# A change to a kernel

A Trainium2 kernel in raw Bass. Each change is traced through the code before it is run; then its result is given, and at the end why.

## The inputs

From the reference program:

~~~python
kernel_name = 'mk_metaformer_d2_conv_nchw128_67af74'
~~~

The reference program's inputs, by name, type and shape:

~~~text
x: float32 [4, 128, 128, 128]
L0_conv_w_off: float32 [18, 128, 3, 3]
L0_conv_w_conv: float32 [128, 128, 3, 3]
L0_ffn_router_w: float32 [128, 8]
L0_ffn_router_b: float32 [8]
L0_ffn_expert_w: float32 [8, 128, 128]
L0_ffn_expert_b: float32 [8, 128]
L1_conv_alphas: float32 [128, 128]
L1_conv_betas: float32 [128, 128]
L1_ffn_gate_w: float32 [64, 128]
L1_ffn_gate_b: float32 [64]
L1_ffn_weight1: float32 [64, 129, 512]
L1_ffn_weight2: float32 [64, 513, 128]
~~~

## The kernel

This version passes the check below. Parts that the changes do not touch are left out, as marked.

~~~python
from contextlib import ExitStack
import numpy as np
import concourse.bass as bass
from concourse import mybir
F32 = mybir.dt.float32
BF16 = mybir.dt.bfloat16
I32 = mybir.dt.int32
U32 = mybir.dt.uint32
ALU = mybir.AluOpType
ACT = mybir.ActivationFunctionType
AX = mybir.AxisListType
B, C, H, W = 4, 128, 128, 128
NG = B * H // 4
GI = H // 4
# ... lines 15 to 21 left out
    def wait_ge(self, sem, value):
        if value > 0 and self.seen.get(sem.num, 0) < value:
            self.seen[sem.num] = value
            self.e.wait_ge(sem, value)
def retire(nc, sems):
    with nc.Block() as block:
        @block.gpsimd
        def _(e):
            for s in sems:
                e.sem_clear(s)
def setup_phase(nc, ctx, ins, k, xtp):
    sem = lambda n: ctx.enter_context(nc.semaphore("s_" + n))
    zeroed, filled, loaded, w_in, border, summed, centred = (
        sem(n) for n in ("zeroed", "filled", "loaded", "w_in", "border", "summed", "centred"))
    T = ctx.enter_context(nc.psum_tensor("s_t", [128, 162], F32))
    with nc.Block() as block:
        @block.vector
        def _(e):
            e.memset(k["zero"][:, :], 0.0).then_inc(zeroed, 1)
            e.memset(k["mhalf"][:, :], -0.5)
            e.memset(k["ones"][:, :], 1.0).then_inc(filled, 1)
            e.wait_ge(summed, 1)
            e.scalar_tensor_tensor(out=k["wof"][:, :], in0=T[:, :], scalar=-1.0 / 128, in1=k["wraw"][:, :],
                                   op0=ALU.mult, op1=ALU.add).then_inc(centred, 1)
            e.wait_ge(centred, 1)
        @block.tensor
        def _(e):
            e.wait_ge(filled, 1)
# ... lines 50 to 52 left out
        def _(e):
# ... lines 54 to 57 left out
            e.dma_start(k["cx"][:, :, :], ins["cx"][:, :, :]).then_inc(loaded, 16)
            e.dma_start(k["cy"][:, :, :], ins["cy"][:, :, :]).then_inc(loaded, 16)
# ... lines 60 to 67 left out
                e.dma_start(g[:, 131 * 128:136 * 128], k["zero"][:, 0:640]).then_inc(border, 16)
            e.wait_ge(loaded, 80)
            e.wait_ge(w_in, 16)
            e.wait_ge(border, 16 * 4 * B)
# ... lines 72 to 83 stand in the diff
    b, q = divmod(G, GI)
    return range(b * NCB + 4 * q, b * NCB + (4 * q + 4 if q < GI - 1 else NCB))
def tap_rows(n):
    c = centre(n)[1]
    return max(0, 1 - c), min(3, H + 1 - c)
def products(n, odd):
    return n // 2 if odd else (n + 1) // 2
def runs(first, count, ring):
    out = []
    while count:
        m = min(count, ring - first % ring)
        out.append((first, first % ring, m))
        first, count = first + m, count - m
    return out
def last_centre(G):
    b, q = divmod(G, GI)
    return b * NCB + 4 * q + 5
def order_a():
# ... lines 102 to 154 left out
            put(t0 + 19, "x1_out", s - 1)
    out = []
    windows = 0
# ... lines 158 to 164 stand in the diff
        out += at.get(slot, ())
    return out
def phase_a(nc, ctx, ins, k, xtp, offd, x1d):
    S = lambda name, shape, dt=F32: ctx.enter_context(nc.sbuf_tensor(name, shape, dt))
    xin = S("a_xin", [128, NX, 512])
    st = S("a_st", [128, 2, 4, 6]); mv = S("a_mv", [128, 2, 4, 2]); rs = S("a_rs", [128, 2, 8])
    tn = S("a_tn", [128, NTN, 4, 128])
    yr = S("a_yr", [128, NYR * 162 + 216])
# ... lines 173 to 182 stand in the diff
    TK = P("a_tk", [128, 4, 128])
    YO = P("a_yo", [128, 512])
    YB = [P("a_yb0", [128, 2, 162]), YO[:, 0:324].rearrange("p (r f) -> p r f", r=2)]
    OF = YO[:, 324:396].rearrange("p (r f) -> p r f", r=4)
    SB = P("a_sb", [128, 4, 512])
# ... lines 188 to 192 left out
    turned, convolved, shifted, sampled, conv_out = (
        sem(n) for n in ("turned", "convolved", "shifted", "sampled", "conv_out"))
    normed, y_ready, on_ready, bent, sr_ready = (sem(n) for n in ("normed", "y_ready", "on_ready", "bent", "sr_ready"))
    filled, bn_done, mv_ready, reached, clipped, weighed_dve, turned_s, x1_ready = (
        sem(n) for n in ("filled", "bn_done", "mv_ready", "reached", "clipped", "weighed_dve", "turned_s", "x1_ready"))
    rs_step, z_step, oc_ready, hats_ready, weighed_pool = (
        sem(n) for n in ("rs_step", "z_step", "oc_ready", "hats_ready", "weighed_pool"))
    x_in = [sem(f"x_in{i}") for i in range(NX)]
    tn_out = [sem(f"tn_out{i}") for i in range(NTN)]
    on_out = [sem(f"on_out{i}") for i in range(2)]
    x1_out = [sem(f"x1_out{i}") for i in range(2)]
# ... lines 204 to 215 stand in the diff
        z_count[G] = total
    def tensor(e):
        w = Once(e)
        for o in order:
            if o[0] == "turn":
                G = o[1]
                w.wait_ge(x_in[G % NX], 16 * (G // NX + 1))
                w.wait_ge(mv_ready, G)
                w.wait_ge(normed, 2 * G)
                for r in range(4):
                    t = e.transpose(TK[:, r, :], xin[:, G % NX, r * 128:(r + 1) * 128], k["ident"][:, :])
                t.then_inc(turned, 1)
            elif o[0] == "conv":
                _, G, h = o
# ... lines 230 to 232 left out
                for r in range(2):
                    t = e.matmul(YB[h][:, r, :], xin[:, G % NX, (2 * h + r) * 128:(2 * h + r + 1) * 128],
                                 k["wof"][:, :], start=True, stop=True)
                t.then_inc(convolved, 1)
            elif o[0] == "shift":
# ... lines 238 to 240 left out
                w.wait_ge(y_ready, 4 * min(G + 2, NG))
                for kx in range(3):
                    t = e.matmul(OF[:, :, :], k["shift"][:, kx, :], zz[:, G % 2, :, kx, :], start=(kx == 0),
# ... lines 244 to 262 stand in the diff
                w.wait_ge(x1_ready, G)
                w.wait_ge(sr_ready, last_centre(G) + 1)
                kr, kx = divmod(t_, 3)
                a = 4 * G % NSR * 1152
                rows = sr[:, a:a + 4 * 1152].rearrange("p (r t x) -> p r t x", r=4, t=9)
                t = e.matmul(OB[:, :].rearrange("p (r x) -> p r x", r=4), k["wcv"][:, 3 * (2 - kr) + kx, :],
                             rows[:, :, t_, :], start=(t_ == 0), stop=(t_ == 8))
                if t_ == 8:
                    t.then_inc(conv_out, 1)
    def scalar(e):
        w = Once(e)
        for o in order:
            if o[0] == "norm":
                _, G, h = o
# ... lines 277 to 294 left out
            elif o[0] == "y_out":
                _, G, h = o
                b, q = divmod(G, GI)
                for r in (2 * h, 2 * h + 1):
                    y = 4 * q + r
                    k0, k1 = max(0, 1 - y), min(3, H + 1 - y)
# ... lines 301 to 303 left out
                    for first, slot, m in runs(b * H + y - 1 + k0, k1 - k0, NYR):
                        kr = first - (b * H + y - 1)
                        d = slot * 162 + kr * 54
                        a = e.activation(yr[:, d:d + 216 * m].rearrange("p (k f) -> p k f", f=216)[:, :, 0:54],
                                         YB[r // 2][:, r % 2, 54 * kr:54 * (kr + m)].rearrange(
                                             "p (k f) -> p k f", f=54),
                                         ACT.Identity, bias=k["zero"][:, 0:1], scale=rs[:, G % 2, 4 + r:5 + r])
                    a.then_inc(y_ready, 1)
            elif o[0] == "offs":
# ... lines 313 to 317 left out
                e.copy(on[:, G % 2, :, :], OF[:, :, :]).then_inc(on_ready, 1)
            elif o[0] == "bend":
                G = o[1]
                v = hh[:, G % 2, 0:len(chunk(G))].rearrange("p c t i -> p (c t i)")
# ... lines 322 to 337 stand in the diff
        e.memset(oc[:, :], 0.0)
        e.memset(sx[:, :, :, :], 0.0).then_inc(filled, 1)
        for o in order:
            if o[0] == "stats":
                G = o[1]
                w.wait_ge(turned, G + 1)
                w.wait_ge(rs_step, 4 * (G - 1))
                for i in range(4):
                    e.bn_stats(st[:, G % 2, i, :], TK[:, i, :]).then_inc(bn_done, 1)
                for i in range(4):
                    w.wait_ge(bn_done, 4 * G + i + 1)
                    a = e.bn_aggr(mv[:, G % 2, i, :], st[:, G % 2, i, :])
                a.then_inc(mv_ready, 1)
# ... lines 351 to 356 left out
            elif o[0] == "clip":
                G = o[1]
                v = hh[:, G % 2, 0:len(chunk(G))].rearrange("p c t i -> p (c t i)")
                w.wait_ge(bent, G + 1)
                e.tensor_scalar(v, v, 1.0, 1.0, ALU.min, ALU.subtract).then_inc(clipped, 1)
            elif o[0] == "prod" and o[1] % 2 == 0:
                n = o[1]
                b, c = centre(n)
                G = b * GI + min((c + 1) // 4, GI - 1)
# ... lines 366 to 382 stand in the diff
                w.wait_ge(x1_out[G % 2], 16 * (G // 2))
                e.tensor_tensor(xo[:, G % 2, :], OB[:, :], xin[:, G % NX, :], ALU.add).then_inc(x1_ready, 1)
    def gpsimd(e):
        w = Once(e)
        for o in order:
            if o[0] == "scale":
                G = o[1]
                i = G % 2
                w.wait_ge(mv_ready, G + 1)
                w.wait_ge(normed, 2 * G - 2)
                w.wait_ge(y_ready, 4 * (G - 1))
                e.tensor_scalar(rs[:, i, 0:4], mv[:, i, :, 1], 1e-6, None, ALU.add).then_inc(rs_step, 1)
                w.wait_ge(rs_step, 4 * G + 1)
                e.tensor_tensor(rs[:, i, 4:8], rs[:, i, 0:4], k["mhalf"][:, 0:4], ALU.pow).then_inc(rs_step, 1)
                w.wait_ge(rs_step, 4 * G + 2)
                e.tensor_tensor(rs[:, i, 0:4], rs[:, i, 4:8], mv[:, i, :, 0], ALU.mult).then_inc(rs_step, 1)
                w.wait_ge(rs_step, 4 * G + 3)
                e.tensor_scalar(rs[:, i, 0:4], rs[:, i, 0:4], -1.0, 0.0, ALU.mult, ALU.add).then_inc(rs_step, 1)
            elif o[0] == "prod" and o[1] % 2 == 1:
                n = o[1]
                b, c = centre(n)
                G = b * GI + min((c + 1) // 4, GI - 1)
# ... lines 405 to 413 stand in the diff
                q = G % GI
                v = yr[:, 4 * G % NYR * 162:(4 * G % NYR + 4) * 162].rearrange("p (r k f) -> p r k f", r=4, k=3)
                z = zz[:, G % 2, :, :, :].rearrange("p r k f -> p r (k f)")
# ... lines 417 to 419 left out
                if q < GI - 1:
                    e.tensor_tensor(z, v[:, :, 0, :], v[:, :, 1, :], ALU.add).then_inc(z_step, 1)
                else:
                    e.tensor_tensor(z[:, 0:3], v[:, 0:3, 0, :], v[:, 0:3, 1, :], ALU.add).then_inc(z_step, 1)
# ... lines 424 to 426 left out
                e.tensor_tensor(z[:, r0:4], z[:, r0:4], v[:, r0:4, 2, :], ALU.add).then_inc(z_step, 1)
            elif o[0] == "hats":
                G = o[1]
                cs = chunk(G)
                w.wait_ge(filled, 1)
# ... lines 432 to 434 left out
                    w.wait_ge(weighed_pool, products(chunk(G - 1)[0], 1))
                for first, slot, m in runs(cs[0], len(cs), NOC):
                    i = first - cs[0]
# ... lines 438 to 446 stand in the diff
                b, q = divmod(G, GI)
                w.wait_ge(filled, 1)
                w.wait_ge(on_ready, G + 1)
# ... lines 450 to 452 left out
                if n0 % NOC + 6 <= NOC:
                    d = n0 % NOC * 18 + 12
                    f = e.tensor_copy(
                        bass.AP(oc[:, :].tensor, oc[:, d:d + 1].offset,
                                [list(oc[:, :].ap[0]), [18, 4], [12, 3], [1, 6]]), v)
                else:
                    for kn in range(3):
                        for first, slot, m in runs(n0 + kn, 4, NOC):
                            r = first - n0 - kn
# ... lines 462 to 466 left out
    def sync(e):
        w = Once(e)
        for o in order:
            if o[0] == "load":
                G = o[1]
                b, q = divmod(G, GI)
                w.wait_ge(x1_ready, G + 1 - NX)
# ... lines 474 to 493 stand in the diff
                w.wait_ge(x1_ready, G + 1)
                e.dma_start(x1d[b * 128:(b + 1) * 128, 4 * q * W:4 * q * W + 512],
                            xo[:, G % 2, :]).then_inc(x1_out[G % 2], 16)
# ... lines 497 to 508 left out
def far_flag(nc, ctx, k):
    S = lambda name, shape, dt=F32: ctx.enter_context(nc.sbuf_tensor(name, shape, dt))
# ... lines 511 to 513 left out
    with nc.Block() as block:
        @block.vector
        def _(e):
# ... lines 517 to 530 left out
        def _(e):
# ... lines 532 to 535 left out
        def _(e):
            e.wait_ge(flagged, 1)
        @block.gpsimd
        def _(e):
            e.wait_ge(flagged, 1)
        @block.sync
        def _(e):
            e.wait_ge(flagged, 1)
def far_rows(nc, ins, k, xtp, offd, x1d):
    with ExitStack() as ctx:
        S = lambda name, shape, dt=F32: ctx.enter_context(nc.sbuf_tensor(name, shape, dt))
# ... lines 547 to 555 left out
        with nc.Block() as block:
            @block.sync
            def _(e):
# ... lines 559 to 561 left out
            def _(e):
# ... lines 563 to 565 left out
            def _(e):
                e.wait_ge(started, 16)
            @block.scalar
            def _(e):
                e.wait_ge(started, 16)
            @block.gpsimd
            def _(e):
# ... lines 573 to 578 left out
        def row(b, y):
            with nc.Block() as block:
                @block.sync
                def _(e):
                    e.dma_start(orow[:, :], offd[:, bass.ds(b * (H * 18) + y * 18, 18)]).then_inc(off_in, 16)
                    e.dma_start(xr[:, :], ins["x"][bass.ds(b * 128, 128), bass.ds(y * W, W)]).then_inc(x_in, 16)
                    e.wait_ge(added, 1)
                    e.dma_start(x1d[bass.ds(b * 128, 128), bass.ds(y * W, W)], xo[:, :]).then_inc(row_out, 16)
# ... lines 587 to 590 left out
                def _(e):
# ... lines 592 to 602 left out
                def _(e):
# ... lines 604 to 608 left out
                def _(e):
# ... lines 610 to 623 left out
                    e.tensor_scalar(fr[:, 0], fr[:, 1], -1.0, 1.0, ALU.mult, ALU.add).then_inc(stepped, 1)
                    e.tensor_tensor(ps[:, :, :], fl[:, :, :], ct[:, :, :], ALU.add).then_inc(stepped, 1)
# ... lines 626 to 631 left out
                    e.scalar_tensor_tensor(out=xf[:, 0, :], in0=ps[:, :, 0], scalar=float(PC), in1=ps[:, :, 1],
                                           op0=ALU.mult, op1=ALU.add).then_inc(stepped, 1)
                    e.wait_ge(stepped, 11)
                    e.tensor_scalar(xf[:, 0, :], xf[:, 0, :], bb[:, 0:1], None, ALU.add).then_inc(stepped, 1)
                    e.wait_ge(stepped, 12)
                    for j, o in ((1, 1), (2, PC), (3, PC + 1)):
                        e.tensor_scalar(xf[:, j, :], xf[:, 0, :], float(o), None, ALU.add).then_inc(stepped, 1)
# ... lines 639 to 643 left out
                    e.tensor_scalar(ct[:, :, 0:1], ct[:, :, 0:1], 1.0, None, ALU.add).then_inc(stepped, 1)
# ... lines 645 to 647 left out
                    for t_ in range(9):
                        e.tensor_scalar(g[:, t_, 0, :], g[:, t_, 0, :], wt[:, 0, t_:t_ + 1], None,
                                        ALU.mult).then_inc(summed, 1)
                        for j in range(1, 4):
                            e.wait_ge(summed, 4 * t_ + j)
                            e.scalar_tensor_tensor(out=g[:, t_, 0, :], in0=g[:, t_, j, :],
                                                   scalar=wt[:, j, t_:t_ + 1], in1=g[:, t_, 0, :],
                                                   op0=ALU.mult, op1=ALU.add).then_inc(summed, 1)
                    e.wait_ge(convolved, 1)
                    e.wait_ge(x_in, 16)
                    e.tensor_tensor(xo[:, :], PO[:, 0:128], xr[:, :], ALU.add).then_inc(added, 1)
                @block.gpsimd
                def _(e):
# ... lines 661 to 672 left out
            with nc.Block() as block:
                @block.gpsimd
                def _(e):
# ... lines 676 to 678 left out
        with nc.Fori(0, B) as b:
            with nc.Block() as block:
                @block.vector
                def _(e):
# ... lines 683 to 685 left out
            with nc.Block() as block:
                @block.vector
                def _(e):
# ... lines 689 to 709 left out
    for G in range(NG):
# ... lines 711 to 727 left out
def phase_bc(nc, ctx, ins, k, x1d, x2d, x3d, pd):
    S = lambda name, shape, dt=F32: ctx.enter_context(nc.sbuf_tensor(name, shape, dt))
# ... lines 730 to 749 left out
    sem = lambda n: ctx.enter_context(nc.semaphore("b_" + n))
# ... lines 751 to 778 left out
    def tensor(e):
# ... lines 780 to 788 left out
        for o in order:
# ... lines 790 to 804 left out
            elif stage == "turn_scale":
                w.wait_ge(scaled, G + 7)
                e.matmul(X[:, 0:4], rev[:, :], rs[:, u, 0:4], start=True, stop=True).then_inc(scale_turned, 1)
# ... lines 808 to 842 left out
    def scalar(e):
        w = Once(e)
        w.wait_ge(const_in, 16 * 4)
        for o in order:
# ... lines 847 to 852 left out
            elif stage == "turn_p":
# ... lines 854 to 856 left out
                e.copy(pT[:, G % NPT, :], X[0:64, 0:128]).then_inc(x_free, 1)
            elif stage == "turn_scale":
                w.wait_ge(scale_turned, G + 1)
                e.copy(rsr[:, G, :], X[:, 0:4]).then_inc(x_free, 1)
            elif stage == "turn2":
# ... lines 862 to 864 left out
                e.copy(xa[:, G % 3], T2[:, :, :]).then_inc(xa_ready, 1)
            elif stage == "place":
# ... lines 867 to 869 left out
                e.copy(xf[:, unit[G], :, 127:0:-1], xn[:, u, :, 1:128]).then_inc(placed, 1)
# ... lines 871 to 878 left out
            elif stage == "turn3":
                w.wait_ge(turned3, G + 1)
                w.wait_ge(gated, G - 1)
                e.copy(tnT3[:, u, :], T3[:, :]).then_inc(tnT3_ready, 1)
# ... lines 883 to 893 left out
    def vector(e):
# ... lines 895 to 906 left out
        e.scalar_tensor_tensor(out=gw[:, :, :], in0=X[:, 136:392].rearrange("p (a b) -> p a b", a=2),
                               scalar=-1.0 / 128, in1=gw[:, :, :], op0=ALU.mult, op1=ALU.add).then_inc(centred, 1)
# ... lines 909 to 913 left out
        for stage, G in order:
# ... lines 915 to 924 left out
            elif stage == "weights":
# ... lines 926 to 959 left out
                if G < NG:
                    w.wait_ge(w_step, 4 * G + 1)
                    e.tensor_reduce(sm[:, u, :], pm[:, u], AX.X, ALU.add).then_inc(w_step, 1)
# ... lines 963 to 966 left out
                if G < NG:
                    w.wait_ge(w_step, 4 * G + 3)
                    e.tensor_tensor(rr[:, u, 1, :], rr[:, u, 0, :], rs[:, u, 4:8], ALU.mult).then_inc(w_step, 1)
                    w.wait_ge(w_step, 4 * G + 4)
                    w.wait_ge(p_turned, G - 1)
                    e.tensor_tensor(pp[:, u], pm[:, u, None, :, :].to_broadcast([128, 2, 4, 8]),
                                    rr[:, u, :, :, None].to_broadcast([128, 2, 4, 8]), ALU.mult).then_inc(p_ready, 1)
            elif stage == "mixed":
# ... lines 975 to 977 left out
                e.tensor_tensor(xn[:, u], ZE[u][:, :, :], x1[:, G % NX1], ALU.add).then_inc(x2_ready, 1)
# ... lines 979 to 1009 left out
    def gpsimd(e):
        w = Once(e)
        for stage, G in order:
            u = G % 2
            if stage == "scales":
# ... lines 1015 to 1023 left out
                e.tensor_tensor(sv, st[:, u, c, 2], st[:, u, c, 5], ALU.add).then_inc(s_step, 1)
# ... lines 1025 to 1031 left out
                e.tensor_scalar(dd, dd, 0.5, 0.0, ALU.mult, ALU.add).then_inc(s_step, 1)
# ... lines 1033 to 1035 left out
                e.tensor_tensor(ss[:, u, 2, c], sv, dd, ALU.add).then_inc(s_step, 1)
# ... lines 1037 to 1039 left out
                e.tensor_tensor(rs[:, u, c], ss[:, u, 2, c], k["mhalf"][:, c], ALU.pow).then_inc(scaled, 1)
    def sync(e):
# ... lines 1042 to 1049 left out
        for stage, G in order:
# ... lines 1051 to 1085 left out
            elif stage == "store3":
                w.wait_ge(x3_ready, G + 1)
                for y, r in shifted_rows(G):
                    e.dma_start(image_of(x3d, G)[:, y, :], x3t[:, G % 3, r, :]).then_inc(x3_out[G % 3], 16)
# ... lines 1090 to 1099 left out
def phase_de(nc, ctx, ins, k, x3d, od, out):
    S = lambda name, shape, dt=F32: ctx.enter_context(nc.sbuf_tensor(name, shape, dt))
    NP_, NCH, EC, NGR, NW, NX = B // 2, 8, 8, 16, 7, 6
# ... lines 1103 to 1119 left out
    xt = S("e_x", [128, NX, 4, 128]); xo = S("e_o", [128, NX, 512])
    bank = [ctx.enter_context(nc.psum_tensor(f"d_b{i}", [128, 512], F32)) for i in range(6)]
    IB = ctx.enter_context(nc.psum_tensor("d_i", [128, 2, 512], F32))
    P0, HT, HB, OB = bank[0], bank[1], bank[2:4], bank[4:6]
    PB = bank[0:4]
    ident = k["ident"]
    sem = lambda n: ctx.enter_context(nc.semaphore("d_" + n))
# ... lines 1127 to 1130 left out
    ov_in = [sem(f"ov_in{i}") for i in range(NP_)]
    x_in = [sem(f"x_in{i}") for i in range(NX)]
    x_out = [sem(f"x_out{i}") for i in range(NX)]
    b1_turned, pl_turned, spread, hidden, turned_h, project, scattered, turned = (
        sem(n) for n in ("b1_turned", "pl_turned", "spread", "hidden", "turned_h", "project", "scattered", "turned"))
    b1_ready, exp_ready, plT_ready, ib_ready, hr_ready, gelu_ready, moved_act = (
        sem(n) for n in ("b1_ready", "exp_ready", "plT_ready", "ib_ready", "hr_ready", "gelu_ready", "moved_act"))
    cleared, top, index_ready, weight_ready, bn_done, mv_ready, pool_step, hb_ready, a_step, oo_ready, ov_ready, \
        xg_ready, moved_dve = (sem(n) for n in (
            "cleared", "top", "index_ready", "weight_ready", "bn_done", "mv_ready", "pool_step", "hb_ready",
            "a_step", "oo_ready", "ov_ready", "xg_ready", "moved_dve"))
    scale_step, bi_ready = sem("scale_step"), sem("bi_ready")
# ... lines 1143 to 1155 left out
    def tensor(e):
# ... lines 1157 to 1166 left out
        w.wait_ge(plT_ready, NP_)
        w.wait_ge(cleared, 4)
        for g in range(NGR + 2):
# ... lines 1170 to 1177 left out
            if 1 <= g < NGR + 1:
                w.wait_ge(hr_ready, g)
                w.wait_ge(hb_ready, g - 1)
                for ch in range(4):
                    t = e.transpose(HT[:, 128 * ch:128 * ch + 128], hr[:, (g - 1) % 2, ch:512:4], ident[:, :])
                t.then_inc(turned_h, 1)
            if g >= 2:
                f = g - 2
                c = f // 2
# ... lines 1187 to 1194 stand in the diff
                t.then_inc(project, 1)
            if g in (1, 9):
                a = g // 8
                w.wait_ge(ib_ready, a)
                for kk in range(8):
                    w.wait_ge(bi_ready, 8 * a + kk + 1)
                    t = e.matmul(IB[:, kk // 4, (kk % 4) * 128:(kk % 4 + 1) * 128], bi[:, kk, :], ident[:, :],
                                 start=True, stop=True)
                t.then_inc(spread, 1)
        w.wait_ge(a_step, 16 * NP_ - NP_)
        w.wait_ge(ib_ready, NP_)
        for a in range(NP_):
            w.wait_ge(ov_ready, a + 1)
            w.wait_ge(xg_ready, a)
            for kk in range(8):
                D = IB[:, kk // 4, (kk % 4) * 128:(kk % 4 + 1) * 128]
                t = e.matmul(D, A[:, a, kk, :], ov[:, a, :], start=True, stop=True)
            t.then_inc(scattered, 1)
        w.wait_ge(hb_ready, NGR)
        for G in range(NG):
            w.wait_ge(x_in[G % NX], 16 * (G // NX + 1))
            w.wait_ge(moved_act if G % 2 else moved_dve, (G - 4) // 2 + 1)
# ... lines 1217 to 1219 left out
    def scalar(e):
# ... lines 1221 to 1226 left out
        e.copy(b1t[:, :, :], P0[:, 0:256].rearrange("p (c e) -> p c e", c=4)).then_inc(b1_ready, 1)
# ... lines 1228 to 1231 left out
        for g in range(NGR + 1):
            if g < NGR:
                w.wait_ge(hidden, g + 1)
                w.wait_ge(turned_h, g - 1)
                e.copy(hr[:, g % 2, :], HB[g % 2][:, :]).then_inc(hr_ready, 1)
# ... lines 1237 to 1241 left out
            if g in (1, 9):
# ... lines 1243 to 1245 left out
                e.copy(ib[:, :, :].rearrange("p (a k) c -> p a (k c)", a=2), IB[:, :, :]).then_inc(ib_ready, 1)
        for G in range(NG):
            b, h = divmod(G, GI)
# ... lines 1249 to 1255 stand in the diff
        for i in range(NX):
            w.wait_ge(x_out[i], 16 * ((NG - i + NX - 1) // NX))
    def vector(e):
        w = Once(e)
        for a in range(NP_):
# ... lines 1261 to 1267 left out
            e.tensor_tensor(cf[:, a, :], cf[:, a, :], io[:, 1, :], ALU.add).then_inc(top, 1)
# ... lines 1269 to 1271 left out
            for kk in range(8):
                w.wait_ge(top, n + 6 + kk - 1)
                e.scalar_tensor_tensor(out=hit[:, kk % 2, :], in0=io[:, 0, :], scalar=pf[:, a, kk:kk + 1],
                                       in1=cf[:, a, :], op0=ALU.is_equal, op1=ALU.mult,
                                       accum_out=ixf[:, a, kk:kk + 1]).then_inc(top, 1)
            w.wait_ge(const_in, 16 * 3)
            w.wait_ge(top, n + 14)
            e.tensor_scalar(wr[:, a, :], ixf[:, a, :], float(H * W), -float(H * W), ALU.is_ge, ALU.mult).then_inc(top, 1)
            w.wait_ge(top, n + 15)
            e.scalar_tensor_tensor(out=ixf[:, a, :], in0=ixf[:, a, :], scalar=base[:, a:a + 1], in1=wr[:, a, :],
                                   op0=ALU.add, op1=ALU.add).then_inc(top, 1)
# ... lines 1283 to 1287 left out
            e.tensor_reduce(sm[:, a, 0:1], gx[:, a, :], AX.X, ALU.add).then_inc(top, 1)
# ... lines 1289 to 1294 left out
        for a in range(NP_):
            for kk in range(8):
                w.wait_ge(got[kk], 16 * (a + 1))
                e.bn_stats(st[:, a, kk, :], xg[:, a, kk, :]).then_inc(bn_done, 1)
            for kk in range(8):
# ... lines 1300 to 1306 stand in the diff
            w.wait_ge(scale_step, 2 * a + 2)
            e.tensor_tensor(cw[:, a, 0, :], tv[:, a, :], rs[:, a, 1, :], ALU.mult).then_inc(pool_step, 1)
            w.wait_ge(pool_step, n + 1)
            e.tensor_tensor(cw[:, a, 1, :], cw[:, a, 0, :], mv[:, a, :, 0], ALU.mult).then_inc(pool_step, 1)
            w.wait_ge(pool_step, n + 2)
            e.tensor_reduce(cm[:, a, :], cw[:, a, 1, :], AX.X, ALU.add).then_inc(pool_step, 1)
# ... lines 1313 to 1315 left out
            for kk in range(1, 8):
                w.wait_ge(pool_step, n + 3 + kk)
                e.scalar_tensor_tensor(out=pl[:, a, :], in0=xg[:, a, kk, :], scalar=cw[:, a, 0, kk:kk + 1],
                                       in1=pl[:, a, :], op0=ALU.mult, op1=ALU.add).then_inc(pool_step, 1)
        w.wait_ge(b1_ready, 1)
        for g in range(NGR + 2):
# ... lines 1322 to 1329 left out
            if g >= 2:
                a, kk = divmod(g - 2, 8)
# ... lines 1332 to 1335 left out
                e.tensor_scalar(dst[:, :, :], ib[:, :, :], ixf[:, a, kk:kk + 1], tv[:, a, kk:kk + 1],
                                ALU.is_equal, ALU.mult).then_inc(a_step, 1)
                if kk:
                    w.wait_ge(a_step, n + 1)
                    e.tensor_tensor(A[:, a], A[:, a], eq[:, :, :], ALU.add).then_inc(a_step, 1)
# ... lines 1341 to 1345 left out
        for a in range(NP_):
            w.wait_ge(ov_in[a], 16)
            e.tensor_tensor(ov[:, a, :], ov[:, a, :], b2r[:, :], ALU.add).then_inc(ov_ready, 1)
        for a in range(NP_):
            w.wait_ge(scattered, a + 1)
            xv = xg[:, a].rearrange("p (h k) c -> p h (k c)", h=2)
            e.tensor_tensor(xv, IB[:, :, :], xv, ALU.add).then_inc(xg_ready, 1)
# ... lines 1353 to 1373 stand in the diff
                e.tensor_scalar(bi[:, kk, :], k["ones"][:, :], ixf[:, a, kk:kk + 1], None,
                                ALU.mult).then_inc(bi_ready, 1)
        n = 0
        for a in range(NP_):
            w.wait_ge(xg_ready, a + 1)
            for kk in range(8):
                w.wait_ge(put, 16 * n)
                e.indirect_dma_start(
                    out=x3d[:, :], out_offset=bass.IndirectOffsetOnAxis(ap=gi[:, a, kk:kk + 1], axis=0),
                    in_=xg[:, a, kk, :], in_offset=None).then_inc(put, 16)
                n += 1
        w.wait_ge(put, 16 * n)
    def sync(e):
# ... lines 1387 to 1392 left out
        for i, (m, c) in enumerate(chunks):
            if i >= NW:
                used, last = chunks[i - NW]
                w.wait_ge(hidden if used == 1 else project, 2 * last + 2)
# ... lines 1397 to 1408 left out
        w.wait_ge(od_out, 16 * 8)
        for a in range(NP_):
            e.dma_start(ov[:, a, :], od[128 * a:128 * a + 128, :]).then_inc(ov_in[a], 16)
# ... lines 1412 to 1418 stand in the diff
        block.scalar(scalar)
        block.vector(vector)
        block.gpsimd(gpsimd)
        block.sync(sync)
def program(nc, ins, out, dbg):
    with ExitStack() as ctx:
        S = lambda name, shape, dt=F32: ctx.enter_context(nc.sbuf_tensor(name, shape, dt))
        D = lambda name, shape: dbg(name, shape)
        k = {
            "zero": S("zero", [128, 640]), "mhalf": S("mhalf", [128, 12]), "ones": S("ones", [128, 128]),
# ... lines 1429 to 1432 left out
        offd = D("offd", [128, B * H * 18])
        x1d = D("x1d", [B * 128, H * W])
        x2d = D("x2d", [B * H * W, 128])
        x3d = D("x3d", [B * H * W, 128])
        pd = D("pd", [NPT * 32, 128])
        od = D("od", [B * E1, 128])
# ... lines 1439 to 1445 stand in the diff
            with ExitStack() as c1:
                phase_a(nc, c1, ins, k, xtp, offd, x1d)
            with ExitStack() as c1:
# ... lines 1449 to 1454 left out
        with ExitStack() as c2:
            phase_bc(nc, c2, ins, k, x1d, x2d, x3d, pd)
        with ExitStack() as c3:
            phase_de(nc, c3, ins, k, x3d, od, out)
def constants():
    ident = np.eye(128, dtype=np.float32)
    shift = np.zeros((128, 3, 128), np.float32)
    for kx in range(3):
# ... lines 1463 to 1471 stand in the diff
    i = np.arange(16 * GI)
    io[:, 0, :] = i
    io[:, 1, :] = 512 * (i % (8 * GI) // 8) + 256 * (i // (8 * GI)) + 128
    far[:, :, 0] = np.arange(9)[None, :] // 3 - 1
    far[:, :, 1] = np.arange(9)[None, :] % 3 - 1 + np.arange(128)[:, None]
    rev = np.ascontiguousarray(ident[:, (128 - np.arange(128)) % 128])
    return {"io": io, "rev": rev, "ident": ident, "shift": shift, "cx": np.ascontiguousarray(cx), "cy": np.ascontiguousarray(cy), "base": base, "far": far}
OUTN = ["out"]
DBG = ["xtp", "offd", "x1d", "x2d", "x3d"]
def kernel(**inputs):
    import concourse.bacc as _bacc
    from concourse.bass_utils import run_bass_kernel_spmd as _run
    a = {n: np.ascontiguousarray(v) for n, v in inputs.items()}
    arr = {"x": a["x"].reshape(B * 128, H * W)}
    wo = a["L0_conv_w_off"][:, :, ::-1].transpose(1, 2, 3, 0)
    arr["wof"] = np.ascontiguousarray(wo.reshape(128, 162))
# ... lines 1488 to 1514 left out
~~~

## The check

Each version is built for the chip and then run in the instruction-level simulator with its race detector on. The run must end, and the outputs must be finite and agree with the reference within bounds. A version can fail by a data race, a semaphore race, a deadlock, NaN or inf, wrong values, a read of memory that it has not written, or a refusal by the build. The simulator fills memory that was never written with NaN and refuses most reads of bytes that still belong to an earlier tile.

## Change 1, to the kernel above

~~~diff
--- before.py
+++ after.py
@@ -72,12 +72,13 @@
     retire(nc, (zeroed, filled, loaded, w_in, border, summed, centred))
 NCB = H + 2
 NCEN = B * NCB
-NI = 24
-NK = 5 * NI
+NPAIR = NCEN // 2
+NI, NJ = 10, 6
+NU_, NWIN = 6, 6
+NE = NI * NJ // 2
 NX, NTN, NYR, NOC = 9, 3, 12, 32
 NST, NTP, NWB, NSR = 2, 4, 2, 12
 REACH = 2.0
-NE = NK // 4
 def centre(n):
     return n // NCB, n % NCB - 1
 def chunk(G):
@@ -158,7 +159,7 @@
     for slot in range(-12, end + 20):
         if slot in samples:
             n = samples[slot]
-            while windows < min(n + NWB, NCEN):
+            while n % 2 == 0 and windows < min(n // 2 + NWB, NPAIR):
                 out.append(("window", windows))
                 windows += 1
             out.append(("sample", n))
@@ -173,10 +174,10 @@
     zz = S("a_zz", [128, 2, 4, 3, 18])
     on = S("a_on", [128, 2, 4, 18])
     oc = S("a_oc", [128, NOC * 18 + 36])
-    hh = S("a_hh", [128, 2, 6, 9, NI + 5])
-    sx = S("a_sx", [128, NST, 9, 128])
-    tt = S("a_tt", [128, NTP, 4, 2, 288])
-    win = S("a_win", [128, NWB, 2, 4, 128])
+    hh = S("a_hh", [128, 2, 6, 9, NI + NJ])
+    sx = S("a_sx", [128, NST, 9, 64])
+    tt = S("a_tt", [128, NTP, 2, 2, 288])
+    win = S("a_win", [128, NWB, NWIN, 2, 128])
     sr = S("a_sr", [128, NSR * 1152 + 1536])
     xo = S("a_xo", [128, 2, 512])
     P = lambda name, shape: ctx.enter_context(nc.psum_tensor(name, shape, F32))
@@ -204,12 +205,11 @@
     win_in = [sem(f"win_in{i}") for i in range(NWB)]
     order = order_a()
     win_rows, win_count, total = {}, {}, [0] * NWB
-    for n in range(NCEN):
-        c = centre(n)[1]
-        new = range(c - 2, c + 3) if c - NWB < -1 else range(c + 3 - NWB, c + 3)
-        win_rows[n] = new
-        total[n % NWB] += 16 * 4 * len(new)
-        win_count[n] = total[n % NWB]
+    for p in range(NPAIR):
+        c = centre(2 * p)[1]
+        win_rows[p] = range(c - 2, c + 4) if c < 3 else range(c, c + 4)
+        total[p % NWB] += 16 * 4 * len(win_rows[p])
+        win_count[p] = total[p % NWB]
     z_count, total = {}, 0
     for G in range(NG):
         total += 2 if G % GI < GI - 1 else 3
@@ -244,19 +244,20 @@
                                  stop=(kx == 2))
                 t.then_inc(shifted, 1)
             elif o[0] == "sample":
-                n = o[1]
-                k0, k1 = tap_rows(n)
-                w.wait_ge(win_in[n % NWB], win_count[n])
-                w.wait_ge(turned_s, n + 1)
-                w.wait_ge(sr_ready, n)
-                for h in range(2):
-                    for j in range(4):
+                p, h = divmod(o[1], 2)
+                w.wait_ge(win_in[p % NWB], win_count[p])
+                w.wait_ge(turned_s, 2 * p + 2)
+                w.wait_ge(sr_ready, 2 * p + h)
+                for i in range(NWIN // 2):
+                    for j in range(2):
                         for q in range(4):
-                            m = tt[32 * q:32 * q + NE, n // 2 % NTP, j, n % 2, :].rearrange("p (t x) -> p t x", t=9)
-                            d = SB[:, q, 0:288].rearrange("p (t x) -> p t x", t=9)
-                            t = e.matmul(d[:, 3 * k0:3 * k1, 16 * h:16 * h + 16],
-                                         win[32 * q:32 * q + NE, n % NWB, h, j, :],
-                                         m[:, 3 * k0:3 * k1, 16 * h:16 * h + 16], start=(j == 0), stop=(j == 3))
+                            u = NU_ * (NWIN // 2 * h + i)
+                            m = tt[32 * q:32 * q + NE, p % NTP, j, 0, u:u + 1]
+                            m = bass.AP(m.tensor, m.offset, [list(m.ap[0]), [96, 6], [31, 3], [1, NU_]])
+                            d = SB[:, q, 0:324].rearrange("p (k t x) -> p k t x", k=6, t=3)
+                            t = e.matmul(d[:, :, :, NU_ * i:NU_ * i + NU_],
+                                         win[32 * q:32 * q + NE, p % NWB, NWIN // 2 * h + i, j, :], m,
+                                         start=(j == 0), stop=(j == 1))
                 t.then_inc(sampled, 1)
             elif o[0] == "out":
                 _, G, t_ = o
@@ -322,16 +323,24 @@
                 w.wait_ge(hats_ready, G + 1)
                 e.activation(v, v, ACT.Abs).then_inc(bent, 1)
             elif o[0] == "sample":
-                n = o[1]
-                b, c = centre(n)
-                k0, k1 = tap_rows(n)
-                w.wait_ge(sampled, n + 1)
+                p, h = divmod(o[1], 2)
+                b, c = centre(2 * p)
                 R = b * H + c - 1
-                w.wait_ge(conv_out, (R + k1 - 1 - NSR) // 4 + 1)
-                for kr in range(k0, k1):
-                    d = (R + kr) % NSR * 1152 + kr * 384
-                    a = e.copy(sr[:, d:d + 384].rearrange("p (t q x) -> p t q x", t=3, q=4),
-                               SB[:, :, 96 * kr:96 * kr + 96].rearrange("p q (t x) -> p t q x", t=3))
+                w.wait_ge(sampled, 2 * p + h + 1)
+                w.wait_ge(conv_out, (min(R + 3, b * H + H - 1) - NSR) // 4 + 1)
+                if 0 <= c - 1 and c + 2 < H and R % NSR + 4 <= NSR:
+                    parts = [(0, 2, 0, 3)]
+                else:
+                    parts = [(i, 1, first - R - i, m) for i in range(2) for first, _, m in
+                             runs(R + i + tap_rows(2 * p + i)[0],
+                                  tap_rows(2 * p + i)[1] - tap_rows(2 * p + i)[0], NSR)]
+                for kx in range(3):
+                    x, m = (18 - kx, 14 + kx) if h else (0, 18 - kx)
+                    for i, ni, kr, nk in parts:
+                        d = sr[:, (R + i + kr) % NSR * 1152 + kr * 384 + kx * 128 + x:][:, 0:1]
+                        v = SB[:, 0, (9 * i + 3 * kr + kx) * 18 + (0 if h else kx):][:, 0:1]
+                        a = e.copy(bass.AP(d.tensor, d.offset, [list(d.ap[0]), [1152, ni], [1536, nk], [32, 4], [1, m]]),
+                                   bass.AP(v.tensor, v.offset, [list(v.ap[0]), [162, ni], [54, nk], [512, 4], [1, m]]))
                 a.then_inc(sr_ready, 1)
     def vector(e):
         w = Once(e)
@@ -366,17 +375,19 @@
                 i = n - chunk(G)[0]
                 w.wait_ge(clipped, G + 1)
                 w.wait_ge(turned_s, n + 1 - NST)
-                e.tensor_tensor(sx[:, n % NST, :, 0:NK].rearrange("p t (j i) -> p t j i", j=5),
-                                hh[:, G % 2, i, :, None, 0:NI].to_broadcast([128, 9, 5, NI]),
-                                hh[:, G % 2, i, :, NI:NI + 5, None].to_broadcast([128, 9, 5, NI]),
+                e.tensor_tensor(sx[:, n % NST, :, 0:NI * NJ].rearrange("p t (j i) -> p t j i", j=NJ),
+                                hh[:, G % 2, i, :, None, 0:NI].to_broadcast([128, 9, NJ, NI]),
+                                hh[:, G % 2, i, :, NI:NI + NJ, None].to_broadcast([128, 9, NJ, NI]),
                                 ALU.mult).then_inc(weighed_dve, 1)
             elif o[0] == "turn_s":
                 n = o[1]
                 p = n // 2
                 w.wait_ge(weighed_pool if n % 2 else weighed_dve, n // 2 + 1)
-                w.wait_ge(sampled, n + 1 - 2 * NTP)
-                e.transpose(tt[:, p % NTP, :, n % 2, :].rearrange("p w (t x) -> p t w x", t=9),
-                            sx[:, n % NST, :, :].rearrange("p t (e w) -> p t w e", w=4)).then_inc(turned_s, 1)
+                w.wait_ge(sampled, 2 * (p - NTP) + 2)
+                v = sx[:, n % NST, :, 0:1]
+                e.transpose(tt[:, p % NTP, :, n % 2, :].rearrange("p j (t x) -> p t j x", t=9),
+                            bass.AP(v.tensor, v.offset, [list(v.ap[0]), [64, 9], [NE, 2], [1, 32]])
+                            ).then_inc(turned_s, 1)
             elif o[0] == "residual":
                 G = o[1]
                 w.wait_ge(conv_out, G + 1)
@@ -405,9 +416,9 @@
                 i = n - chunk(G)[0]
                 w.wait_ge(clipped, G + 1)
                 w.wait_ge(turned_s, n + 1 - NST)
-                e.tensor_tensor(sx[:, n % NST, :, 0:NK].rearrange("p t (j i) -> p t j i", j=5),
-                                hh[:, G % 2, i, :, None, 0:NI].to_broadcast([128, 9, 5, NI]),
-                                hh[:, G % 2, i, :, NI:NI + 5, None].to_broadcast([128, 9, 5, NI]),
+                e.tensor_tensor(sx[:, n % NST, :, 0:NI * NJ].rearrange("p t (j i) -> p t j i", j=NJ),
+                                hh[:, G % 2, i, :, None, 0:NI].to_broadcast([128, 9, NJ, NI]),
+                                hh[:, G % 2, i, :, NI:NI + NJ, None].to_broadcast([128, 9, NJ, NI]),
                                 ALU.mult).then_inc(weighed_pool, 1)
             elif o[0] == "zsum":
                 G = o[1]
@@ -438,9 +449,9 @@
                     v = oc[:, slot * 18:(slot + m) * 18].rearrange("p (c t d) -> p c t d", c=m, t=9)
                     e.tensor_tensor(hh[:, G % 2, i:i + m, :, 0:NI], v[:, :, :, 1:2].to_broadcast([128, m, 9, NI]),
                                     k["cx"][:, None, :, :].to_broadcast([128, m, 9, NI]), ALU.add)
-                    y = (centre(first)[1] + 10) % 5
-                    a = e.tensor_tensor(hh[:, G % 2, i:i + m, :, NI:NI + 5], v[:, :, :, 0:1].to_broadcast([128, m, 9, 5]),
-                                        k["cy"][:, y:y + m, None, :].to_broadcast([128, m, 9, 5]), ALU.add)
+                    y = (centre(first)[1] + 6) % 6
+                    a = e.tensor_tensor(hh[:, G % 2, i:i + m, :, NI:NI + NJ], v[:, :, :, 0:1].to_broadcast([128, m, 9, NJ]),
+                                        k["cy"][:, y:y + m, None, :].to_broadcast([128, m, 9, NJ]), ALU.add)
                 a.then_inc(hats_ready, 1)
             elif o[0] == "place":
                 G = o[1]
@@ -474,20 +485,20 @@
                 e.dma_start(xin[:, G % NX, :],
                             ins["x"][b * 128:(b + 1) * 128, 4 * q * W:4 * q * W + 512]).then_inc(x_in[G % NX], 16)
             elif o[0] == "window":
-                n = o[1]
-                b, c = centre(n)
-                last = b * GI + min(GI - 1, (c + 2) // 4)
+                p = o[1]
+                b, c = centre(2 * p)
+                last = b * GI + min(GI - 1, (c + 3) // 4)
                 w.wait_ge(tn_out[last % NTN], 16 * (last // NTN + 1))
                 if last % GI:
                     w.wait_ge(tn_out[(last - 1) % NTN], 16 * ((last - 1) // NTN + 1))
-                w.wait_ge(sampled, n + 1 - NWB)
-                for y in win_rows[n]:
+                w.wait_ge(sampled, 2 * (p - NWB) + 2)
+                for y in win_rows[p]:
+                    i = (y + 6) % 6
                     for q in range(4):
                         src = bass.AP(xtp.tensor, (b * PIX + (y + 3) * PC + 32 * q) * 128,
-                                      [[4 * 128, NI // 4], [16 * 128, 2], [1, 512]])
-                        d = 32 * q + NI // 4 * ((y + 10) % 5)
-                        e.dma_start(win[d:d + NI // 4, n % NWB].rearrange("p h j x -> p h (j x)"), src
-                                    ).then_inc(win_in[n % NWB], 16)
+                                      [[128, NI], [NU_ * 128, NWIN], [1, 128]])
+                        d = 32 * q + NI * (i % 3)
+                        e.dma_start(win[d:d + NI, p % NWB, :, i // 3, :], src).then_inc(win_in[p % NWB], 16)
             elif o[0] == "x1_out":
                 G = o[1]
                 b, q = divmod(G, GI)
@@ -1187,8 +1198,8 @@
                 w_ready(w, (2, c))
                 w.wait_ge(gelu_ready, f + 1)
                 w.wait_ge(oo_ready, f // 4 - 1)
-                for j in range(4):
-                    for ch in range(4):
+                for ch in range(4):
+                    for j in range(4):
                         t = e.matmul(OB[f // 4 % 2][32 * j:32 * j + B, f % 4 * 128:f % 4 * 128 + 128],
                                      hs[:, f % 2, j, ch, :], w2(c)[:, 4 * (f % 2) + j, ch, :],
                                      start=(ch == 0), stop=(ch == 3))
@@ -1249,7 +1260,8 @@
             if G % 2:
                 w.wait_ge(turned, G + 1)
                 w.wait_ge(x_out[G % NX], 16 * (G // NX))
-                e.copy(xo[:, G % NX, :], PB[G % 4][:, :]).then_inc(moved_act, 1)
+                e.copy(xo[:, G % NX, :].rearrange("c (p r) -> c r p", r=4),
+                       PB[G % 4][:, :].rearrange("c (r p) -> c r p", r=4)).then_inc(moved_act, 1)
             w.wait_ge(moved_act if G % 2 else moved_dve, G // 2 + 1)
             e.dma_start(out[b * 128:(b + 1) * 128, h * 512:h * 512 + 512], xo[:, G % NX, :]
                         ).then_inc(x_out[G % NX], 16)
@@ -1300,7 +1312,6 @@
                 w.wait_ge(bn_done, 8 * a + kk + 1)
                 t = e.bn_aggr(mv[:, a, kk, :], st[:, a, kk, :])
             t.then_inc(mv_ready, 1)
-        for a in range(NP_):
             n = POOLS * a
             w.wait_ge(weight_ready, a + 1)
             w.wait_ge(mv_ready, a + 1)
@@ -1353,21 +1364,25 @@
         for G in range(0, NG, 2):
             w.wait_ge(turned, G + 1)
             w.wait_ge(x_out[G % NX], 16 * (G // NX))
-            e.tensor_copy(xo[:, G % NX, :], PB[G % 4][:, :]).then_inc(moved_dve, 1)
+            e.tensor_copy(xo[:, G % NX, :].rearrange("c (p r) -> c r p", r=4),
+                          PB[G % 4][:, :].rearrange("c (r p) -> c r p", r=4)).then_inc(moved_dve, 1)
     def gpsimd(e):
         w = Once(e)
+        def scales(a):
+            w.wait_ge(mv_ready, a + 1)
+            e.tensor_scalar(rs[:, a, 0, :], mv[:, a, :, 1], 1e-5, None, ALU.add).then_inc(scale_step, 1)
+            w.wait_ge(scale_step, 2 * a + 1)
+            e.tensor_tensor(rs[:, a, 1, :], rs[:, a, 0, :], k["mhalf"][:, 0:8], ALU.pow).then_inc(scale_step, 1)
         for a in range(NP_):
             w.wait_ge(index_ready, a + 1)
             for kk in range(8):
+                if a and kk == 4:
+                    scales(0)
                 w.wait_ge(got[kk], 16 * a)
                 e.indirect_dma_start(
                     out=xg[:, a, kk, :], out_offset=None, in_=x3d[:, :],
                     in_offset=bass.IndirectOffsetOnAxis(ap=gi[:, a, kk:kk + 1], axis=0)).then_inc(got[kk], 16)
-        for a in range(NP_):
-            w.wait_ge(mv_ready, a + 1)
-            e.tensor_scalar(rs[:, a, 0, :], mv[:, a, :, 1], 1e-5, None, ALU.add).then_inc(scale_step, 1)
-            w.wait_ge(scale_step, 2 * a + 1)
-            e.tensor_tensor(rs[:, a, 1, :], rs[:, a, 0, :], k["mhalf"][:, 0:8], ALU.pow).then_inc(scale_step, 1)
+        scales(1)
         for a in range(NP_):
             w.wait_ge(spread, a)
             for kk in range(8):
@@ -1412,7 +1427,7 @@
         for G in range(NG):
             w.wait_ge(put, 16 * 8 * (G // (2 * GI) + 1))
             w.wait_ge(turned, G + 1 - NX)
-            e.dma_start(xt[:, G % NX], x3d[G * 512:G * 512 + 512, :].rearrange("(r w) c -> w r c", w=128)
+            e.dma_start(xt[:, G % NX], x3d[G * 512:G * 512 + 512, :].rearrange("(p r) c -> p r c", r=4)
                         ).then_inc(x_in[G % NX], 16)
     with nc.Block() as block:
         block.tensor(tensor)
@@ -1439,7 +1454,7 @@
         with ExitStack() as ca:
             SA = lambda name, shape, dt=F32: ca.enter_context(nc.sbuf_tensor(name, shape, dt))
             k |= {"wof": SA("wof", [128, 162]), "shift": SA("shift", [128, 3, 128]), "wcv": SA("wcv", [128, 9, 128]),
-                  "cx": SA("cx", [128, 9, NI]), "cy": SA("cy", [128, 10, 5])}
+                  "cx": SA("cx", [128, 9, NI]), "cy": SA("cy", [128, 12, NJ])}
             with ExitStack() as c0:
                 k["wraw"] = c0.enter_context(nc.sbuf_tensor("wraw", [128, 162], F32))
                 setup_phase(nc, c0, ins, k, xtp)
@@ -1463,9 +1478,10 @@
         x = np.arange(max(0, 1 - kx), min(128, 129 - kx))
         shift[x + kx - 1, kx, x] = 1.0
     x, t, i = np.arange(128)[:, None, None], np.arange(9)[None, :, None], np.arange(NI)[None, None, :]
-    cx = (x % 16 + t % 3 + 2 - i).astype(np.float32)
-    m, j = np.arange(10)[:, None], np.arange(5)[None, :]
-    cy = np.broadcast_to(((m - j + 2) % 5 - 2).astype(np.float32)[None], (128, 10, 5))
+    cx = ((x % 32 + t % 3) % NU_ + 2 - i).astype(np.float32)
+    m, j = np.arange(12)[:, None], np.arange(NJ)[None, :]
+    cy = np.where(m % 2 == 1, (m - j + 3) % 6 - 3, (m - j + 2) % 6 - 2).astype(np.float32)
+    cy = np.broadcast_to(cy[None], (128, 12, NJ))
     base = (np.arange(128)[:, None] // 64 + 2 * np.arange(2)[None, :]).astype(np.float32) * (H * W)
     far = np.zeros((128, 9, 2), np.float32)
     io = np.zeros((128, 2, 16 * GI), np.float32)
~~~

### Trace

1. Hunks in order.
- Constants: NI 24→10, NJ=6, NU_=6, NWIN=6, NPAIR=260, NE=30 as before. NWB stays 2, NTP 4, NSR 12.
- Order: windows are now issued per pair of centres.
- Buffers `hh`, `sx`, `tt`, `win` are reshaped.
- `win_rows` and `win_count` are per pair.
- PE sample: half h of pair p covers both centres, with a hand-built AP on `tt` and output in SB banks 0..3.
- ScalarE sample: hand-built copies SB→`sr`.
- DVE/Pool products use NJ. `turn_s` has a new wait and a hand-built input.
- Hats: `cy` index modulo 6.
- Sync window: new layout of `win`.
- Phase de: ch/j loops swapped, pixels permuted on load and evacuation, the two bn/pool loops merged, `scales` moved.
- `cy` and `cx` constants are rebuilt.

2. Window rows. The pair's first centre is c=-1,1,3,...,127. p=0 loads rows -3..2 and p=1 loads -1..4. p=2 has c=3 and loads 3..6; its slot 0 keeps rows 1,2 from p=0. Together 1..6 are c-2..c+3. Last c=127 needs row 130, the same highest row as the old c=128 plus 2. Columns reach 32·3+6·5+9=135, equal to the old 96+16+23. All six (y+6)%6 places are filled by the first load of each slot.

3. Window semaphores. Pair p waits `sampled` ≥ 2(p-2)+2, and `sampled` rises once per half, so both halves of p-2 are done. PE had waited `win_count[p-2]` by then, so no older DMA on that semaphore is pending. The `tn_out` waits: c=4q-1 needs groups q-1 and q; c=4q+1 needs q and q+1. `(c + 3) // 4` yields q and q+1, and last-1 is waited too. The early window at sample n needs group G+1, which `shift` of G already needs convolved. The order lines are left out, so no more is claimed.

4. Constants. A tap sits at padded column x+kx+2. With x%32+kx=6w+r, the window index is r+2, which is what `cx` holds; reach 2 gives 0..9, inside NI. Odd c needs c-y in -3..2, and (m-j+3)%6-3 gives that. Even c needs -2..3, and the other branch gives that. m has the parity of c. The largest y+m is 9, within 12.

5. Products and transpose. `sx` elements 0..59 are products; 60..63 are zeroed by the memset before `filled`. The transpose reads 0..31 and 30..61 per tap, so nothing unwritten is read. Output row e of half j holds product 30j+e. `win` puts row slot i at partition 10·(i%3), half i//3, which agrees.

6. PE operand of sample, with numbers. `tt` is [128, 4, 2, 2, 288], with strides 1152 per slot, 576 per j, 288 per member. The AP is `[[96, 6], [31, 3], [1, NU_]]` from `tt[..., j, 0, u:u+1]`. Stride 96 for six steps spans both members. For kx the address is 32kx+(u-kx), right for valid x. What is the far end? For h=1, i=2, u=6·5=30. The last element is 480+62+30+5=577, but one j block ends at 575. Elements 576 and 577 lie past it.
- j=0: they are the first two of j=1, member 0, written by `turn_s` of 2p and covered by `turned_s` ≥ 2p+2.
- j=1: they are `tt[:, p%4+1, 0, 0, 0:2]`, the first elements of the next pair's slot. For p%4=3 they are past the tensor's row, in whatever is allocated after it in the partition; the next printed allocation is `win`.

7. Do these values reach the result? They land at kx=2, columns 16 and 17 of the 18. The copy for h=1 takes `m = 14 + kx` = 16 columns from 0, so they are dropped. Values stay right, but the access exists.

8. Is that access ordered? Slot p+1 is written by DVE at `turn_s(2p+2)`, which waits `sampled` ≥ 2(p+1-4)+2 = 2p-4. Sample 2p+1 makes `sampled` 2p+2, so the writer does not wait for it. The reader waits `w.wait_ge(turned_s, 2 * p + 2)`, while that transpose completes as turned_s 2p+3. Neither side waits for the other. `weighed_dve` and `turned_s` with NST=2 tie the products and transposes to each other. For p=0, slot 1 is either not yet written or being written. A middle pair p=5 reads slot 2, written by `turn_s(12)`, which waits only for sampled 6. A chance chain through `mv_ready` or `x1_ready` could cover some pairs, but no printed wait covers all.

9. The case p=3: slot 4 would be `win` slot 0, w=0, j=0, if adjacent. Window 4 (c=7, rows 7..10, i=1..4) writes there by DMA, waiting only sampled ≥ 6, while sample 7 reads. That is also unordered. The SBUF page of the Trainium skill says an access past the row runs on into the next tensor in the partition.

10. PSUM. Row tile q writes bank q, so different row tiles do not share a bank. Each i group is closed (j=0, j=1) before the next starts, so clearing bits harms none. PE waits `sr_ready` ≥ 2p+h, so SB is free.

11. ScalarE copies. h=0: source column kx, 18-kx elements, x from 0. h=1: column 0 is u=18, hence x=18-kx, 14+kx elements, ending at 31. Destination steps 1152 (centre) and 1152+384=1536 (kr) match slot and kr. The wrap is excluded by `R % NSR + 4 <= NSR` or split by `runs`. The `conv_out` wait covers row R+3. `out` waits for n=4q+5, an odd member, so its pair is complete.

12. Phase de. The j groups use different 32-partition quadrants, whose bits are independent by the PSUM page of the Trainium skill, so ch outside is sound. Pixel 4p+r is loaded to partition p, row r, and written back by "c (p r) -> c r p". `scales(0)` comes after all a=0 gathers were issued, so DVE's `mv_ready` can arrive; DVE's a=0 pool step needs scale_step 2, given there. No cycle appears. `tt` shrinks 18 KiB and `win` grows 4 KiB.

13. Weighing. Arithmetic, window reuse and semaphores hold. The fault is the two-element over-read of `tt` for j=1, i=2, h=1, which races with the next pair's transpose (and for p%4=3 with memory past `tt`). The values are discarded, so wrong numbers are unlikely; an unwritten or out-of-bounds report is possible but depends on timing or on the bound check. The forecast is a data race.

Verdict before the run: it fails with a data race (chance of passing: 20 in 100).

### Result

The version failed with a data race.

~~~text
RaceCondition: Single-core race (core 0)
READ(a_tt) without proper synchronization with prior op WRITE(a_tt) which is DVE instruction #52, but this READ is only synchronized with DVE instructions through #50.
Prior Instruction I-23323 : DVE StreamTranspose wait:S[a_weighed_dve]>=3 out=[dt.float32@a_tt_set+2304:[[4608, 128], [32, 9], [576, 2], [1, 32]]] in=[dt.float32@a_sx_set:[[1152, 128], [64, 9], [30, 2], [1, 32]]]  update:S[a_turned_s]++1
Current Instruction I-299 :  PE Matmult out=[dt.float32@a_sb_set+12:[[2048, 128], [18, 18], [1, 6]]] in=[dt.float32@a_tt_set+1758:[[4608, 30], [96, 6], [31, 3], [1, 6]], dt.float32@a_win_set+2944:[[3072, 30], [1, 128]]] start_tensor_calc=False stop_tensor_calc=True tile_size=(32, 128) tile_position=(0, 0) 
~~~

## Trying a fix

Steps 6 and 8 found this. Offset 1758 is 1152+576+30, so pair 1, j=1, u=30; its last elements are 2304 and 2305, the start of slot 2, which DVE #52 (`turn_s` of centre 4, `weighed_dve` 3) writes unordered. Tap columns end at u=33, so width 4 suffices.

~~~diff
--- before.py
+++ after.py
@@ -254,7 +254,8 @@
                             u = NU_ * (NWIN // 2 * h + i)
                             m = tt[32 * q:32 * q + NE, p % NTP, j, 0, u:u + 1]
-                            m = bass.AP(m.tensor, m.offset, [list(m.ap[0]), [96, 6], [31, 3], [1, NU_]])
+                            nu = min(NU_, 34 - u)
+                            m = bass.AP(m.tensor, m.offset, [list(m.ap[0]), [96, 6], [31, 3], [1, nu]])
                             d = SB[:, q, 0:324].rearrange("p (k t x) -> p k t x", k=6, t=3)
-                            t = e.matmul(d[:, :, :, NU_ * i:NU_ * i + NU_],
+                            t = e.matmul(d[:, :, :, NU_ * i:NU_ * i + nu],
                                          win[32 * q:32 * q + NE, p % NWB, NWIN // 2 * h + i, j, :], m,
                                          start=(j == 0), stop=(j == 1))
~~~

With u=30 the width becomes 4, so the farthest element is 480+62+30+3=575, the last of its j block, for every slot. The copies for h=1 read at most 16 columns, and columns 0 to 15 are still written, so no unwritten PSUM is read. Counts and space are unchanged. The run stopped in pair 1, so a fault later in the order or in the last phase may still be hidden. Chance of passing: 87 in 100.

The patched version passed the check.

The patched version was not run on a chip. The pass confirms that the narrower operand ends the reported race and that the check finds no other fault; it does not prove the other hunks one by one. The patch cures the fault: it removes the access and adds no wait. It gives up only columns 16 and 17 of the last window, which the h=1 copy drops. No other printed place needs mending.

## Why change 1 failed

A compute instruction's access pattern counts with every element it covers, whether its value is used or not: a read must be ordered against whoever writes those elements. The checker applies that rule to the printed waits. In the kernel before the change, the operand was sliced inside one 288-element block of `tt`, so it could not leave its slot.

Only the checker objects: the extra products land in columns that the h=1 copy drops. That follows from the code; no chip run is shown.

The trace in hindsight. The forecast was right and by the real cause. Step 6 decided it with the far end of the operand, and step 8 supplied the two waits that do not meet. Step 8's worry that a chain through `mv_ready` or `x1_ready` might cover some pairs is settled for pair 1 by the message: the read is synchronized only with earlier DVE instructions. Step 8's sentence on p=0, that slot 1 is "either not yet written or being written", is false as it stands, because the transpose of centre 2 may already be complete. That transpose and the same over-read of pair 0 both ran before the report, since pair 1 waits for `turned_s` ≥ 4, and neither was reported; the lines that would show what orders them are left out. Step 9's second access, past the tensor at p%4=3, is not in the message. The patched version lacks it: the widest read of slot 3 now ends at 3·1152 + 1151 = 4607, the row's last element. Step 9 took `win` to lie next to `tt` only as an assumption, and step 3 left the order lines open.

To carry over. When a hand-built access pattern replaces slices so that one regular stride can cover skewed rows, compute its last element for the last block of each slot; if it crosses into the next slot, look for a wait that orders each write there either before or after the read, even where the extra values are later dropped. If it passes the end of the tensor's row, it reads whatever is allocated after it in the partition.
